# DLRM tower kernel: input loads, gather ordering, one-hot lookahead, weight splitting and the output store are rescheduled across engines

A Trainium2 kernel in raw Bass, reviewed for correctness before it was run.

## The reference

~~~python
import numpy as np
import jax
import jax.numpy as jnp
def _softmax(x, axis=-1):
    return jax.nn.softmax(x, axis=axis)
def _gelu(x):
    return jax.nn.gelu(x, approximate=True)
def _silu(x):
    return jax.nn.silu(x)
def _sigmoid(x):
    return jax.nn.sigmoid(x)
def _layernorm(x, axis=-1, eps=1e-05):
    m = jnp.mean(x, axis=axis, keepdims=True)
    v = jnp.var(x, axis=axis, keepdims=True)
    return (x - m) / jnp.sqrt(v + eps)
def _scatter_add(tgt, idx, src, axis=0):
    return tgt.at[idx].add(src)
def _segment_sum(src, seg, n):
    return jax.ops.segment_sum(src, seg, n)
kernel_name = 'mk_dlrm_tower_d1_rec_r8_1a6e3d'
def setup_inputs(seed: int=0):
    np.random.seed(seed)
    _w = jnp.asarray
    def _rec_inputs():
        import jax
        import jax.numpy as jnp
        _tk = jax.random.key(seed)
        ids = jnp.stack([jax.random.randint(jax.random.fold_in(_tk, 200 + f), (2048,), 0, v, jnp.int32) for f, v in enumerate([1250, 1250, 1000, 1000, 1000, 1000, 1250, 125000, 12500, 1000, 1250, 12500, 1000, 1250, 12500, 1250, 12500, 1000, 12500, 12500, 12500, 1000, 1250, 1250, 1000, 1000])], axis=1)
        tbl_0 = 0.05 * jax.random.normal(jax.random.fold_in(_tk, 500 + 0), (1250, 128), jnp.float32)
        tbl_1 = 0.05 * jax.random.normal(jax.random.fold_in(_tk, 500 + 1), (1250, 128), jnp.float32)
        tbl_2 = 0.05 * jax.random.normal(jax.random.fold_in(_tk, 500 + 2), (1000, 128), jnp.float32)
        tbl_3 = 0.05 * jax.random.normal(jax.random.fold_in(_tk, 500 + 3), (1000, 128), jnp.float32)
        tbl_4 = 0.05 * jax.random.normal(jax.random.fold_in(_tk, 500 + 4), (1000, 128), jnp.float32)
        tbl_5 = 0.05 * jax.random.normal(jax.random.fold_in(_tk, 500 + 5), (1000, 128), jnp.float32)
        tbl_6 = 0.05 * jax.random.normal(jax.random.fold_in(_tk, 500 + 6), (1250, 128), jnp.float32)
        tbl_7 = 0.05 * jax.random.normal(jax.random.fold_in(_tk, 500 + 7), (125000, 128), jnp.float32)
        tbl_8 = 0.05 * jax.random.normal(jax.random.fold_in(_tk, 500 + 8), (12500, 128), jnp.float32)
        tbl_9 = 0.05 * jax.random.normal(jax.random.fold_in(_tk, 500 + 9), (1000, 128), jnp.float32)
        tbl_10 = 0.05 * jax.random.normal(jax.random.fold_in(_tk, 500 + 10), (1250, 128), jnp.float32)
        tbl_11 = 0.05 * jax.random.normal(jax.random.fold_in(_tk, 500 + 11), (12500, 128), jnp.float32)
        tbl_12 = 0.05 * jax.random.normal(jax.random.fold_in(_tk, 500 + 12), (1000, 128), jnp.float32)
        tbl_13 = 0.05 * jax.random.normal(jax.random.fold_in(_tk, 500 + 13), (1250, 128), jnp.float32)
        tbl_14 = 0.05 * jax.random.normal(jax.random.fold_in(_tk, 500 + 14), (12500, 128), jnp.float32)
        tbl_15 = 0.05 * jax.random.normal(jax.random.fold_in(_tk, 500 + 15), (1250, 128), jnp.float32)
        tbl_16 = 0.05 * jax.random.normal(jax.random.fold_in(_tk, 500 + 16), (12500, 128), jnp.float32)
        tbl_17 = 0.05 * jax.random.normal(jax.random.fold_in(_tk, 500 + 17), (1000, 128), jnp.float32)
        tbl_18 = 0.05 * jax.random.normal(jax.random.fold_in(_tk, 500 + 18), (12500, 128), jnp.float32)
        tbl_19 = 0.05 * jax.random.normal(jax.random.fold_in(_tk, 500 + 19), (12500, 128), jnp.float32)
        tbl_20 = 0.05 * jax.random.normal(jax.random.fold_in(_tk, 500 + 20), (12500, 128), jnp.float32)
        tbl_21 = 0.05 * jax.random.normal(jax.random.fold_in(_tk, 500 + 21), (1000, 128), jnp.float32)
        tbl_22 = 0.05 * jax.random.normal(jax.random.fold_in(_tk, 500 + 22), (1250, 128), jnp.float32)
        tbl_23 = 0.05 * jax.random.normal(jax.random.fold_in(_tk, 500 + 23), (1250, 128), jnp.float32)
        tbl_24 = 0.05 * jax.random.normal(jax.random.fold_in(_tk, 500 + 24), (1000, 128), jnp.float32)
        tbl_25 = 0.05 * jax.random.normal(jax.random.fold_in(_tk, 500 + 25), (1000, 128), jnp.float32)
        _rk = jax.random.fold_in(_tk, 7)
        r_dense_x = -0.000514642 + 1.00011 * jax.random.normal(jax.random.fold_in(_rk, 101), (2048, 128), jnp.float32)
        W_top1 = 0.0456912 * jax.random.normal(jax.random.fold_in(_tk, 801), (479, 512), jnp.float32)
        W_top2 = 0.0441942 * jax.random.normal(jax.random.fold_in(_tk, 802), (512, 256), jnp.float32)
        W_top3 = 0.0625 * jax.random.normal(jax.random.fold_in(_tk, 803), (256, 1), jnp.float32)
        b_top1 = jnp.zeros((512,), jnp.float32)
        b_top2 = jnp.zeros((256,), jnp.float32)
        return (r_dense_x, ids, tbl_0, tbl_1, tbl_2, tbl_3, tbl_4, tbl_5, tbl_6, tbl_7, tbl_8, tbl_9, tbl_10, tbl_11, tbl_12, tbl_13, tbl_14, tbl_15, tbl_16, tbl_17, tbl_18, tbl_19, tbl_20, tbl_21, tbl_22, tbl_23, tbl_24, tbl_25, W_top1, b_top1, W_top2, b_top2, W_top3)
    r_dense_x, ids, tbl_0, tbl_1, tbl_2, tbl_3, tbl_4, tbl_5, tbl_6, tbl_7, tbl_8, tbl_9, tbl_10, tbl_11, tbl_12, tbl_13, tbl_14, tbl_15, tbl_16, tbl_17, tbl_18, tbl_19, tbl_20, tbl_21, tbl_22, tbl_23, tbl_24, tbl_25, W_top1, b_top1, W_top2, b_top2, W_top3 = _rec_inputs()
    def _L0_rec_setup():
        import jax, jax.numpy as jnp
        import numpy as np
        F = 26
        D = 128
        B = 2048
        _TRIU_I, _TRIU_J = np.triu_indices(F + 1, k=1)
        _TRIU_I = jnp.asarray(_TRIU_I)
        _TRIU_J = jnp.asarray(_TRIU_J)
        key = jax.random.key(seed)
        k1, k2 = jax.random.split(key)
        sparse_x = jax.random.normal(k1, (B, F, D), dtype=jnp.float32)
        dense_x = jax.random.normal(k2, (B, D), dtype=jnp.float32)
        return {'sparse_x': sparse_x, 'dense_x': dense_x}
    _L0_rec_all = _L0_rec_setup()
    _L0_rec_in = {k: v for k, v in _L0_rec_all.items() if k in ()}
    del _L0_rec_all
    return {'r_dense_x': r_dense_x, 'ids': ids, 'tbl_0': tbl_0, 'tbl_1': tbl_1, 'tbl_2': tbl_2, 'tbl_3': tbl_3, 'tbl_4': tbl_4, 'tbl_5': tbl_5, 'tbl_6': tbl_6, 'tbl_7': tbl_7, 'tbl_8': tbl_8, 'tbl_9': tbl_9, 'tbl_10': tbl_10, 'tbl_11': tbl_11, 'tbl_12': tbl_12, 'tbl_13': tbl_13, 'tbl_14': tbl_14, 'tbl_15': tbl_15, 'tbl_16': tbl_16, 'tbl_17': tbl_17, 'tbl_18': tbl_18, 'tbl_19': tbl_19, 'tbl_20': tbl_20, 'tbl_21': tbl_21, 'tbl_22': tbl_22, 'tbl_23': tbl_23, 'tbl_24': tbl_24, 'tbl_25': tbl_25, 'W_top1': W_top1, 'b_top1': b_top1, 'W_top2': W_top2, 'b_top2': b_top2, 'W_top3': W_top3}
def reference(r_dense_x, ids, tbl_0, tbl_1, tbl_2, tbl_3, tbl_4, tbl_5, tbl_6, tbl_7, tbl_8, tbl_9, tbl_10, tbl_11, tbl_12, tbl_13, tbl_14, tbl_15, tbl_16, tbl_17, tbl_18, tbl_19, tbl_20, tbl_21, tbl_22, tbl_23, tbl_24, tbl_25, W_top1, b_top1, W_top2, b_top2, W_top3):
    import jax
    import jax.numpy as jnp
    def _L0_rec_ref(sparse_x, dense_x):
        import jax, jax.numpy as jnp
        import numpy as np
        F = 26
        D = 128
        B = 2048
        _TRIU_I, _TRIU_J = np.triu_indices(F + 1, k=1)
        _TRIU_I = jnp.asarray(_TRIU_I)
        _TRIU_J = jnp.asarray(_TRIU_J)
        combined = jnp.concatenate([sparse_x, dense_x[:, None, :]], axis=1)
        interact = jnp.einsum('bfd,bgd->bfg', combined, combined)
        return interact[:, _TRIU_I, _TRIU_J]
    e = jnp.stack([tbl_0[ids[:, 0]], tbl_1[ids[:, 1]], tbl_2[ids[:, 2]], tbl_3[ids[:, 3]], tbl_4[ids[:, 4]], tbl_5[ids[:, 5]], tbl_6[ids[:, 6]], tbl_7[ids[:, 7]], tbl_8[ids[:, 8]], tbl_9[ids[:, 9]], tbl_10[ids[:, 10]], tbl_11[ids[:, 11]], tbl_12[ids[:, 12]], tbl_13[ids[:, 13]], tbl_14[ids[:, 14]], tbl_15[ids[:, 15]], tbl_16[ids[:, 16]], tbl_17[ids[:, 17]], tbl_18[ids[:, 18]], tbl_19[ids[:, 19]], tbl_20[ids[:, 20]], tbl_21[ids[:, 21]], tbl_22[ids[:, 22]], tbl_23[ids[:, 23]], tbl_24[ids[:, 24]], tbl_25[ids[:, 25]]], axis=1)
    z = _L0_rec_ref(e, r_dense_x)
    z = z.reshape(z.shape[0], -1)
    h = jnp.concatenate([z, r_dense_x], axis=1)
    h = jnp.maximum(h @ W_top1 + b_top1, 0.0)
    h = jnp.maximum(h @ W_top2 + b_top2, 0.0)
    y = h @ W_top3
    return y
_drawn_inputs = setup_inputs
def setup_inputs(seed=0):
    import zlib
    import numpy as np
    out = dict(_drawn_inputs(seed))
    spreads = {'b_top1': (0.0, 0.1), 'b_top2': (0.0, 0.1)}
    factors = {}
    for name, (base, spread) in spreads.items():
        noise = np.random.default_rng([zlib.crc32(name.encode()), seed]).standard_normal(out[name].shape)
        drawn = base * np.exp(spread * noise) if base else spread * noise
        out[name] = jnp.asarray(drawn.astype(out[name].dtype))
    for name, factor in factors.items():
        out[name] = (out[name] * factor).astype(out[name].dtype)
    return out
~~~

## The kernel before

This version passed the check below.

~~~python
import concourse.bass as bass
from concourse import mybir
from contextlib import ExitStack
def dlrm_tower_kernel(nc, x, ids, ids_t, gathered, held, w1, b1, w2, b2, w3, out):
    fp32 = mybir.dt.float32
    f32r = mybir.dt.float32r
    i32 = mybir.dt.int32
    u32 = mybir.dt.uint32
    ALU = mybir.AluOpType
    ACT = mybir.ActivationFunctionType
    B, D = x.shape
    NG, NH = len(gathered), len(held)
    F = NG + 1 + NH
    DENSE = NG
    TILE = 128
    UNIT = 2
    UNITS = 2
    UC = UNIT * TILE
    COLS = UNITS * UC
    TURNS = B // COLS
    FP = 32
    S = 4
    BANK = 512
    GB = 4
    BATCHES = UC // S // GB
    GROUPS = COLS // S
    PAIRS = F * (F - 1) // 2
    ZC = 3
    ZR = PAIRS // ZC
    H1, H2 = w1.shape[1], w2.shape[1]
    N1, N2 = H1 // 128, H2 // 128
    ROWS = held[0][1].shape[0]
    HC = -(-ROWS // 128)
    HR = ROWS // HC
    BANKS = [(f, min(4, NG - f)) for f in range(0, NG, 4)]
    NB = len(BANKS)
    MID = [(j, min(4, F - j)) for j in range(0, F, 4)]
    NM = len(MID)
    MA, MV = (NM + 1) // 2, NM // 2
    assert NM == 7 and N1 == 4 and N2 == 2 and ZC * ZR == PAIRS and HC * HR == ROWS
    def merged(*spans):
        at = [(start + (end - start) * (n + 0.5) / len(steps), m, n, step)
              for m, (steps, start, end) in enumerate(spans) for n, step in enumerate(steps)]
        return [step for *_, step in sorted(at)]
    def steps(u, later):
        mid, z, l1, l2, l3 = ([(kind, k) for k in range(n)] if later else []
                              for kind, n in (("mid", NM), ("z", ZC), ("l1", N1), ("l2", N2), ("l3", 1)))
        rows = [("rows", w) for w in range(UNIT * NB)]
        held = [("held", o) for o in range(NH)]
        gram = [("gram", b) for b in range(BATCHES)]
        half = BATCHES // UNIT
        out = [("hot", 0), ("hot", 1)]
        first, last = (mid + z, l1) if u == 0 else (l2, l3)
        for step in merged((rows[:NB], 0, 0.5), (held, 0.1, 1), (first, 0.05, 0.6), (last, 0.65, 1)):
            out.append(step)
            if step[0] == "held" and step[1] + 2 < NH:
                out.append(("hot", step[1] + 2))
        out.append(("dense", 0))
        out += merged((rows[NB:], 0, 0.9), (gram[:half], 0.1, 1))
        return out + gram[half:]
    banks = [(u, *step) for u in range(UNITS) for step in steps(u, False)
             if step[0] in ("rows", "held", "dense")]
    NE = len(banks)
    nth = {bank: e for e, bank in enumerate(banks)}
    rings = {"in": [b for b in banks if b[1] != "held"], "held": [b for b in banks if b[1] == "held"]}
    slot_of, before = {}, {}
    for ring in rings.values():
        assert len(ring) % 2 == 0
        for r, bank in enumerate(ring):
            slot_of[bank] = r % 2
            before[bank] = (ring[r - 2], -1 if r < 2 else 0)
    def by_vector(kind, k):
        return kind == "rows" and k >= NB and k % 2 == 0
    act_nth, dve_nth = {}, {}
    for bank in banks:
        if not by_vector(*bank[1:]):
            act_nth[bank] = len(act_nth)
        if by_vector(*bank[1:]) or bank[1] == "dense":
            dve_nth[bank] = len(dve_nth)
    NA, NV = len(act_nth), len(dve_nth)
    mix_order = [("mid", m) for m in range(NM)] + [("z", c) for c in range(ZC)] + \
        [("l1", n) for n in range(N1)] + [("l2", n) for n in range(N2)] + [("l3", 0)]
    mix = {what: n % 2 for n, what in enumerate(mix_order)}
    ctx = ExitStack()
    with ctx:
        def sb(name, shape, dt):
            return ctx.enter_context(nc.sbuf_tensor(name, shape, dt))
        def sem(name):
            return ctx.enter_context(nc.semaphore(name))
        sizes = [GROUPS * F * 4, 2 * N1 * COLS * 4, (2 + N2) * COLS * 4]
        at_gram = -(-nc.sbuf_base // 32) * 32
        sb("shared", [128, sum(sizes) // 4], fp32)
        idx = sb("idx", [128, UNIT, NG + NH], i32)
        emb = sb("emb", [128, UNIT, NG, D], fp32)
        dense = sb("dense", [128, UNIT, D], fp32)
        ident = sb("ident", [128, 128], fp32)
        row_ids = sb("row_ids", [HR, HC], i32)
        ids_row = sb("ids_row", [HR, 2, UC], i32)
        hot = sb("hot", [HR, 2, HC, UC], f32r)
        held_h = sb("held_h", [HR, NH, HC, D], f32r)
        held_l = sb("held_l", [HR, NH, HC, D], f32r)
        feat = sb("feat", [128, UC, FP], fp32)
        feat_v = feat[:, :, :].rearrange("d b f -> d f b")
        den_h = sb("den_h", [128, S, GROUPS], f32r)
        den_l = sb("den_l", [128, S, GROUPS], f32r)
        y = sb("y", [1, COLS], fp32)
        w1z_h = sb("w1z_h", [ZR, ZC, H1], f32r)
        w1z_l = sb("w1z_l", [ZR, ZC, H1], f32r)
        w1d_h = sb("w1d_h", [128, H1], f32r)
        w1d_l = sb("w1d_l", [128, H1], f32r)
        w2_h = sb("w2_h", [128, N1, H2], f32r)
        w2_l = sb("w2_l", [128, N1, H2], f32r)
        w3_sb = sb("w3_sb", [128, N2], fp32)
        b1_sb = sb("b1_sb", [128, N1], fp32)
        b2_sb = sb("b2_sb", [128, N2], fp32)
        at_h1, at_tri, at_end = (at_gram + sum(sizes[:n]) for n in (1, 2, 3))
        placed = [at_gram, at_end]
        def place(name, shape, dt, at):
            size = 4
            for n in shape[1:]:
                size *= n
            assert placed[0] <= at and at + size <= placed[1]
            return nc.alloc_sbuf_tensor_at(name, shape, dt, offset=at)
        gram = place("gram", [128, GROUPS, F], fp32, at_gram)
        z_h = place("z_h", [ZR, ZC, COLS], f32r, at_gram)
        z_l = place("z_l", [ZR, ZC, COLS], f32r, at_gram + ZC * COLS * 4)
        h1_h = place("h1_h", [128, N1, COLS], f32r, at_h1)
        h1_l = place("h1_l", [128, N1, COLS], f32r, at_h1 + N1 * COLS * 4)
        tri = place("tri", [128, S, PAIRS], fp32, at_tri)
        h1_x = place("h1_x", [128, 2, COLS], fp32, at_tri)
        h2 = place("h2", [128, N2, COLS], fp32, at_tri + 2 * COLS * 4)
        held_raw = place("held_raw", [HR, NH, HC, D], fp32, at_gram)
        w1z_raw = sb("w1z_raw", [ZR, ZC, H1], fp32)
        w1d_raw = sb("w1d_raw", [128, H1], fp32)
        w2_raw = sb("w2_raw", [128, N1, H2], fp32)
        def ps(name, shape):
            return ctx.enter_context(nc.psum_tensor(name, shape, fp32))
        ps_in = ps("ps_in", [128, 2, BANK])
        ps_held = ps("ps_held", [128, 2, BANK])
        ps_gram = ps("ps_gram", [128, 2, BANK])
        ps_mix = ps("ps_mix", [128, 2, BANK])
        ids_in = [sem(f"ids_in{h}") for h in range(UNIT)]
        rows_in = [[sem(f"rows_in{h}_{w}") for w in range(NB)] for h in range(UNIT)]
        ids_row_in = [sem(f"ids_row_in{p}") for p in range(2)]
        dense_in = sem("dense_in")
        tile_begun = sem("tile_begun")
        held_in = [sem(f"held_in{o}") for o in range(NH)]
        weights_in = sem("weights_in")
        small_in = sem("small_in")
        cleared = sem("cleared")
        numbered = sem("numbered")
        held_high = sem("held_high")
        held_split = sem("held_split")
        w_high = sem("w_high")
        w_split = sem("w_split")
        hot_made = sem("hot_made")
        bank_full = sem("bank_full")
        act_out = sem("act_out")
        dve_out = sem("dve_out")
        gram_done = sem("gram_done")
        gram_act = sem("gram_act")
        gram_dve = sem("gram_dve")
        mid_done = sem("mid_done")
        mid_act = sem("mid_act")
        mid_dve = sem("mid_dve")
        z_done = sem("z_done")
        z_high = sem("z_high")
        z_low = sem("z_low")
        l1_done = sem("l1_done")
        h1_full = sem("h1_full")
        h1_high = sem("h1_high")
        h1_low = sem("h1_low")
        l2_done = sem("l2_done")
        h2_made = sem("h2_made")
        l3_done = sem("l3_done")
        y_made = sem("y_made")
        y_out = sem("y_out")
        block = ctx.enter_context(nc.Block())
        def reached(eng, s, value):
            if not isinstance(value, int) or value > 0:
                eng.wait_ge(s, value)
        def copied_out(eng, i, *bank):
            if bank in dve_nth:
                reached(eng, dve_out, i * NV + dve_nth[bank] + 1)
            else:
                reached(eng, act_out, i * NA + act_nth[bank] + 1)
        def mids_out(eng, j):
            eng.wait_ge(mid_act, (j + 1) * MA)
            eng.wait_ge(mid_dve, (j + 1) * MV)
        def mid_columns(m):
            first, count = MID[m]
            src = ps_mix[:, mix["mid", m], :].rearrange("p (j s f) -> p j s f", j=4, s=S)
            return [(tri[:, :, b * (b - 1) // 2:b * (b + 1) // 2], src[:, b - first, :, 0:b])
                    for b in range(max(first, 1), first + count)]
        BY_ACT = range(0, 3)
        BY_DVE = range(3, S)
        def products_out(eng, banks):
            reached(eng, gram_act, banks)
            reached(eng, gram_dve, banks)
        def own_block(k, s):
            src = ps_gram[s * FP:(s + 1) * FP, k % 2, 0:GB * S * F] \
                .rearrange("p (g s j) -> p g s j", g=GB, s=S)[:, :, s, :]
            return gram[s * FP:(s + 1) * FP, k * GB:(k + 1) * GB, :], src
        def feature_bank(u, kind, k):
            if kind == "rows":
                h, (first, n) = k // NB, BANKS[k % NB]
                src = ps_in[:, slot_of[u, kind, k], 0:n * TILE].rearrange("d (f b) -> d f b", f=n)
                return src, slice(first, first + n), slice(h * TILE, (h + 1) * TILE)
            if kind == "held":
                return ps_held[:, slot_of[u, kind, k], 0:UC].unsqueeze(1), slice(DENSE + 1 + k, DENSE + 2 + k), \
                    slice(0, UC)
            return ps_in[:, slot_of[u, kind, k], 0:UC].unsqueeze(1), slice(DENSE, DENSE + 1), slice(0, UC)
        def dense_cols(u):
            src = ps_in[:, slot_of[u, "dense", 0], 0:UC].rearrange("d (g s) -> d s g", s=S)
            return src, slice(u * (UC // S), (u + 1) * (UC // S))
        @block.sync
        def _(sp):
            def weights():
                sp.dma_start(w1z_raw[:], w1[0:PAIRS, :].rearrange("(c p) n -> p c n", p=ZR)).then_inc(weights_in, 16)
                sp.dma_start(w1d_raw[:], w1[PAIRS:PAIRS + D, :]).then_inc(weights_in, 16)
                sp.dma_start(w2_raw[:], w2.rearrange("(c p) n -> p c n", p=128)).then_inc(weights_in, 16)
                sp.dma_start(w3_sb[:], w3[:, :]).then_inc(small_in, 16)
                sp.dma_start(b1_sb[:], b1[:, :]).then_inc(small_in, 16)
                sp.dma_start(b2_sb[:], b2[:, :]).then_inc(small_in, 16)
            def loads(i, u):
                n = i * UNITS + u
                for h in range(UNIT):
                    copied_out(sp, i - (u == 0), (u - 1) % UNITS, "rows", (h + 1) * NB - 1)
                    sp.dma_start(idx[:, h, :], ids[bass.ds((n * UNIT + h) * TILE, TILE), :]).then_inc(ids_in[h], 16)
                copied_out(sp, i - (u == 0), (u - 1) % UNITS, "dense", 0)
                sp.dma_start(dense[:], x[bass.ds(n * UC, UC), :].rearrange("(h p) d -> p h d", p=TILE)
                             ).then_inc(dense_in, 16)
                for o in range(NH):
                    if isinstance(i, int) and u == 0 and o == 3:
                        weights()
                    reached(sp, hot_made, n * NH + o - (0 if NH % 2 and o == 0 else 1))
                    column = held[o][0]
                    sp.dma_start(ids_row[:, o % 2, :],
                                 ids_t[column:column + 1, bass.ds(n * UC, UC)].to_broadcast([HR, UC])
                                 ).then_inc(ids_row_in[o % 2], 16)
            def store(j):
                reached(sp, y_made, j + 1)
                sp.dma_start(out[0:1, bass.ds(j * COLS, COLS)], y[0:1, :]).then_inc(y_out, 16)
            for u in range(UNITS):
                loads(0, u)
            with sp.Fori(1, TURNS) as i:
                for u in range(UNITS):
                    loads(i, u)
                store(i - 1)
            store(TURNS - 1)
            sp.wait_ge(y_out, 16 * TURNS)
        @block.gpsimd
        def _(pool):
            nc.gpsimd.iota(row_ids[:], pattern=[[HR, HC]], base=0, channel_multiplier=1).then_inc(numbered, 1)
            pool.wait_ge(cleared, 1)
            nc.gpsimd.affine_select(out=ident[:], in_=ident[:], compare_op=ALU.not_equal, fill=1.0, base=0,
                                    pattern=[[-1, 128]], channel_multiplier=1).then_inc(numbered, 1)
            def gather(i):
                for u in range(UNITS):
                    for h in range(UNIT):
                        pool.wait_ge(ids_in[h], 16 * (i * UNITS + u + 1))
                        pool.sem_inc(tile_begun, 1)
                        for f, (column, table) in enumerate(gathered):
                            pool.indirect_dma_start(
                                emb[:, h, f, :], None, table,
                                bass.IndirectOffsetOnAxis(ap=idx[:, h, column:column + 1].bitcast(u32), axis=0),
                            ).then_inc(rows_in[h][f // 4], 16)
            gather(0)
            with pool.Fori(1, TURNS) as i:
                gather(i)
        @block.tensor
        def _(pe):
            def features(i, u, kind, k):
                bank = (u, kind, k)
                n = i * UNITS + u
                former, turn_before = before[bank]
                copied_out(pe, i + turn_before, *former)
                if kind == "rows":
                    h, w = k // NB, k % NB
                    first, count = BANKS[w]
                    pe.wait_ge(rows_in[h][w], 16 * count * (n + 1))
                    for f in range(count):
                        ins = nc.tensor.transpose(ps_in[:, slot_of[bank], f * TILE:(f + 1) * TILE],
                                                  emb[:, h, first + f, :], ident[:])
                elif kind == "held":
                    pe.wait_ge(hot_made, n * NH + k + 1)
                    if isinstance(i, int) and u == 0:
                        pe.wait_ge(held_split, k + 1)
                    for c in range(HC):
                        for part in (held_h, held_l):
                            ins = nc.tensor.matmul(ps_held[:, slot_of[bank], 0:UC], part[:, k, c, :], hot[:, k % 2, c, :],
                                                   start=c == 0 and part is held_h,
                                                   stop=c == HC - 1 and part is held_l)
                else:
                    pe.wait_ge(dense_in, 16 * (n + 1))
                    for h in range(UNIT):
                        ins = nc.tensor.transpose(ps_in[:, slot_of[bank], h * TILE:(h + 1) * TILE],
                                                  dense[:, h, :], ident[:])
                ins.then_inc(bank_full, 1)
            def products(i, u, b):
                if b % (BATCHES // UNIT) == 0:
                    h = b // (BATCHES // UNIT)
                    tile = [bank for bank in banks if bank[0] == u][:NB + NH + 1 + h * NB]
                    pe.wait_ge(act_out, i * NA + max(act_nth[x] for x in tile if x in act_nth) + 1)
                    pe.wait_ge(dve_out, i * NV + max(dve_nth[x] for x in tile if x in dve_nth) + 1)
                k = u * BATCHES + b
                products_out(pe, i * UNITS * BATCHES + k - 1)
                for g in range(GB):
                    b0 = (b * GB + g) * S
                    ins = nc.tensor.matmul(ps_gram[:, k % 2, g * S * F:(g + 1) * S * F],
                                           feat[:, b0:b0 + S, :], feat[:, b0:b0 + S, 0:F],
                                           start=True, stop=True)
                ins.then_inc(gram_done, 1)
            def layer(o, terms, done, needs=None):
                for n, (w, v) in enumerate(terms):
                    if needs and n in needs:
                        pe.wait_ge(*needs[n])
                    ins = nc.tensor.matmul(o, w, v, start=n == 0, stop=n == len(terms) - 1)
                ins.then_inc(done, 1)
            def later(j, kind, k):
                o = ps_mix[:, mix[kind, k], :]
                if kind == "mid":
                    if k == 0:
                        products_out(pe, (j + 1) * UNITS * BATCHES)
                    if k >= 2 and k % 2:
                        pe.wait_ge(mid_dve, j * MV + k // 2)
                    elif k >= 2:
                        pe.wait_ge(mid_act, j * MA + k // 2)
                    first, count = MID[k]
                    for c in range(count):
                        ins = nc.tensor.transpose(o[:, c * 128:(c + 1) * 128], gram[:, :, first + c], ident[:])
                    ins.then_inc(mid_done, 1)
                elif kind == "z":
                    if k == 0:
                        mids_out(pe, j)
                    if k >= 2:
                        pe.wait_ge(z_low, j * ZC + k - 1)
                    for s in range(S):
                        ins = nc.tensor.transpose(o[:ZR, s * GROUPS:(s + 1) * GROUPS],
                                                  tri[:, s, k * ZR:(k + 1) * ZR], ident[:])
                    ins.then_inc(z_done, 1)
                elif kind == "l1":
                    if k >= 2:
                        pe.wait_ge(h1_high, j * N1 + k - 1)
                    else:
                        pe.wait_ge(z_low, j * ZC + k + 2)
                    n = slice(k * 128, (k + 1) * 128)
                    layer(o, [(w1d_h[:, n], den_h[:, :, :]), (w1d_h[:, n], den_l[:, :, :]),
                              (w1d_l[:, n], den_h[:, :, :])]
                          + [t for c in range(ZC) for t in ((w1z_h[:, c, n], z_h[:, c, :]),
                                                            (w1z_h[:, c, n], z_l[:, c, :]),
                                                            (w1z_l[:, c, n], z_h[:, c, :]))], l1_done,
                          {3: (z_low, j * ZC + 1), 6: (z_low, j * ZC + 2), 9: (z_low, j * ZC + 3)} if k == 0 else None)
                elif kind == "l2":
                    pe.wait_ge(h1_low, j * N1 + N1 - 1 + k)
                    n = slice(k * 128, (k + 1) * 128)
                    layer(o, [t for c in range(N1) for t in ((w2_h[:, c, n], h1_h[:, c, :]),
                                                             (w2_h[:, c, n], h1_l[:, c, :]),
                                                             (w2_l[:, c, n], h1_h[:, c, :]))], l2_done,
                          {9: (h1_low, (j + 1) * N1)} if k == 0 else None)
                else:
                    pe.wait_ge(h2_made, (j + 1) * N2)
                    layer(o[0:1, :], [(w3_sb[:, c:c + 1], h2[:, c, :]) for c in range(N2)], l3_done)
            def turn(i, after):
                for u in range(UNITS):
                    for kind, k in steps(u, after):
                        if kind in ("rows", "held", "dense"):
                            features(i, u, kind, k)
                        elif kind == "gram":
                            products(i, u, k)
                        elif kind != "hot":
                            later(i - 1, kind, k)
                if after:
                    pe.wait_ge(y_made, i)
            pe.wait_ge(numbered, 2)
            pe.wait_ge(cleared, 2)
            turn(0, False)
            pe.wait_ge(w_split, 3)
            pe.wait_ge(small_in, 48)
            with pe.Fori(1, TURNS) as i:
                turn(i, True)
            for kind, k in mix_order:
                later(TURNS - 1, kind, k)
        @block.scalar
        def _(act):
            for o, (_, table) in enumerate(held):
                act.dma_start(held_raw[:, o, :, :], table.rearrange("(c p) d -> p c d", p=HR)
                              ).then_inc(held_in[o], 16)
            def table_high(o):
                act.wait_ge(held_in[o], 16)
                nc.scalar.copy(held_h[:, o, :, :], held_raw[:, o, :, :]).then_inc(held_high, 1)
            def weights_high():
                act.wait_ge(weights_in, 48)
                nc.scalar.copy(w1z_h[:], w1z_raw[:]).then_inc(w_high, 1)
                nc.scalar.copy(w1d_h[:], w1d_raw[:]).then_inc(w_high, 1)
                nc.scalar.copy(w2_h[:], w2_raw[:]).then_inc(w_high, 1)
            def features(i, u, kind, k):
                bank = (u, kind, k)
                if bank not in act_nth:
                    return
                act.wait_ge(bank_full, i * NE + nth[bank] + 1)
                if kind == "dense":
                    src, g = dense_cols(u)
                    nc.scalar.copy(den_h[:, :, g], src)
                src, f, b = feature_bank(u, kind, k)
                nc.scalar.copy(feat_v[:, f, b], src).then_inc(act_out, 1)
            def products(i, u, b):
                k = u * BATCHES + b
                act.wait_ge(gram_done, i * UNITS * BATCHES + k + 1)
                for s in BY_ACT:
                    ins = nc.scalar.copy(*own_block(k, s))
                ins.then_inc(gram_act, 1)
            def later(j, kind, k):
                src = ps_mix[:, mix[kind, k], :]
                if kind == "mid":
                    if k % 2 == 0:
                        act.wait_ge(mid_done, j * NM + k + 1)
                        for to, of in mid_columns(k):
                            ins = nc.scalar.copy(to, of)
                        ins.then_inc(mid_act, 1)
                elif kind == "z":
                    act.wait_ge(z_done, j * ZC + k + 1)
                    nc.scalar.copy(z_h[:, k, :], src[:ZR, :]).then_inc(z_high, 1)
                elif kind == "l1":
                    act.wait_ge(h1_full, j * N1 + k + 1)
                    nc.scalar.activation(h1_h[:, k, :], src, ACT.Relu, bias=b1_sb[:, k:k + 1]).then_inc(h1_high, 1)
                elif kind == "l2":
                    act.wait_ge(l2_done, j * N2 + k + 1)
                    nc.scalar.activation(h2[:, k, :], src, ACT.Relu, bias=b2_sb[:, k:k + 1]).then_inc(h2_made, 1)
            def turn(i, after):
                for u in range(UNITS):
                    for kind, k in steps(u, after):
                        if kind in ("rows", "held", "dense"):
                            features(i, u, kind, k)
                        elif kind == "gram":
                            products(i, u, k)
                        elif kind != "hot":
                            later(i - 1, kind, k)
                        elif not after and u == 0:
                            table_high(k)
                    if not after and u == 0:
                        weights_high()
            turn(0, False)
            act.wait_ge(small_in, 48)
            with act.Fori(1, TURNS) as i:
                turn(i, True)
            for kind, k in mix_order:
                later(TURNS - 1, kind, k)
        @block.vector
        def _(dve):
            nc.vector.memset(ident[:], 0.0).then_inc(cleared, 1)
            nc.vector.memset(feat_v[:, F:FP, :], 0.0).then_inc(cleared, 1)
            def table_low(o):
                dve.wait_ge(held_high, o + 1)
                nc.vector.tensor_tensor(held_l[:, o, :, :], held_raw[:, o, :, :], held_h[:, o, :, :].bitcast(fp32),
                                        ALU.subtract).then_inc(held_split, 1)
            def weights_low():
                dve.wait_ge(w_high, 3)
                nc.vector.tensor_tensor(w1z_l[:], w1z_raw[:], w1z_h[:].bitcast(fp32), ALU.subtract).then_inc(w_split, 1)
                nc.vector.tensor_tensor(w1d_l[:], w1d_raw[:], w1d_h[:].bitcast(fp32), ALU.subtract).then_inc(w_split, 1)
                nc.vector.tensor_tensor(w2_l[:], w2_raw[:], w2_h[:].bitcast(fp32), ALU.subtract).then_inc(w_split, 1)
            def one_hot(i, u, o):
                n = i * UNITS + u
                uses = len(range(o % 2, NH, 2))
                dve.wait_ge(ids_row_in[o % 2], 16 * (n * uses + o // 2 + 1))
                if o >= 2:
                    reached(dve, bank_full, i * NE + nth[u, "held", o - 2] + 1)
                else:
                    last = NH - 2 + o if NH % 2 == 0 else NH - 1 - o
                    reached(dve, bank_full, (i - (u == 0)) * NE + nth[(u - 1) % UNITS, "held", last] + 1)
                nc.vector.tensor_tensor(hot[:, o % 2, :, :], bass.AP(ids_row, (o % 2) * UC, [[2 * UC, HR], [0, HC], [1, UC]]),
                                        bass.AP(row_ids, 0, [[HC, HR], [1, HC], [0, UC]]),
                                        ALU.is_equal).then_inc(hot_made, 1)
            def features(i, u, kind, k):
                bank = (u, kind, k)
                if bank not in dve_nth:
                    return
                if kind == "dense":
                    dve.wait_ge(act_out, i * NA + act_nth[bank] + 1)
                    src, g = dense_cols(u)
                    nc.vector.tensor_tensor(den_l[:, :, g], src, den_h[:, :, g].bitcast(fp32), ALU.subtract
                                            ).then_inc(dve_out, 1)
                else:
                    dve.wait_ge(bank_full, i * NE + nth[bank] + 1)
                    src, f, b = feature_bank(u, kind, k)
                    nc.vector.tensor_copy(feat_v[:, f, b], src).then_inc(dve_out, 1)
            def products(i, u, b):
                k = u * BATCHES + b
                dve.wait_ge(gram_done, i * UNITS * BATCHES + k + 1)
                for s in BY_DVE:
                    ins = nc.vector.tensor_copy(*own_block(k, s))
                ins.then_inc(gram_dve, 1)
            def h1_lower(j, k):
                dve.wait_ge(h1_high, j * N1 + k + 1)
                dve.wait_ge(h1_full, j * N1 + k + 1)
                nc.vector.tensor_tensor(h1_l[:, k, :], h1_x[:, k % 2, :], h1_h[:, k, :].bitcast(fp32),
                                        ALU.subtract).then_inc(h1_low, 1)
            def later(j, kind, k):
                src = ps_mix[:, mix[kind, k], :]
                if kind == "mid" and k % 2:
                    dve.wait_ge(mid_done, j * NM + k + 1)
                    for to, of in mid_columns(k):
                        ins = nc.vector.tensor_copy(to, of)
                    ins.then_inc(mid_dve, 1)
                elif kind == "z":
                    dve.wait_ge(z_high, j * ZC + k + 1)
                    nc.vector.tensor_tensor(z_l[:, k, :], src[:ZR, :], z_h[:, k, :].bitcast(fp32),
                                            ALU.subtract).then_inc(z_low, 1)
                elif kind == "l1":
                    dve.wait_ge(l1_done, j * N1 + k + 1)
                    if k >= 2:
                        dve.wait_ge(h1_low, j * N1 + k - 1)
                    nc.vector.tensor_scalar(h1_x[:, k % 2, :], src, b1_sb[:, k:k + 1], 0.0, ALU.add, ALU.max
                                            ).then_inc(h1_full, 1)
                    if k >= 1:
                        h1_lower(j, k - 1)
                    if k == N1 - 1:
                        h1_lower(j, k)
                elif kind == "l3":
                    dve.wait_ge(l3_done, j + 1)
                    nc.vector.tensor_copy(y[0:1, :].rearrange("o (g s) -> o s g", s=S),
                                          src[0:1, :].rearrange("o (s g) -> o s g", s=S)).then_inc(y_made, 1)
            def turn(i, after):
                for u in range(UNITS):
                    for kind, k in steps(u, after):
                        if kind == "hot":
                            one_hot(i, u, k)
                            if not after and u == 0:
                                table_low(k)
                        elif kind in ("rows", "held", "dense"):
                            features(i, u, kind, k)
                        elif kind == "gram":
                            products(i, u, k)
                        else:
                            later(i - 1, kind, k)
                    if not after and u == 0:
                        weights_low()
                if after:
                    dve.wait_ge(y_out, 16 * i)
            dve.wait_ge(numbered, 1)
            turn(0, False)
            dve.wait_ge(small_in, 48)
            with dve.Fori(1, TURNS) as i:
                turn(i, True)
            for kind, k in mix_order:
                later(TURNS - 1, kind, k)
HELD = 7
def kernel(**inputs):
    import numpy as _np
    import concourse.bacc as _bacc
    from concourse import mybir as _mybir
    from concourse.bass_utils import run_bass_kernel_spmd as _run
    lay = {name: _np.asarray(a) for name, a in inputs.items()}
    nt = lay["ids"].shape[1]
    fewest = min(lay[f"tbl_{t}"].shape[0] for t in range(nt))
    held = [t for t in range(nt) if lay[f"tbl_{t}"].shape[0] == fewest][:HELD]
    gathered = [t for t in range(nt) if t not in held]
    place = gathered + [nt] + held
    row = {}
    for a in range(nt + 1):
        for b in range(a + 1, nt + 1):
            row[a, b] = len(row)
    order = [row[tuple(sorted((place[a], place[b])))] for b in range(nt + 1) for a in range(b)]
    order += list(range(len(row), lay["W_top1"].shape[0]))
    lay["W_top1"] = lay["W_top1"][order]
    lay["ids_t"] = lay["ids"].T
    for name in ("b_top1", "b_top2", "W_top3"):
        lay[name] = lay[name].reshape(-1, 128).T
    nc = _bacc.Bacc("TRN2", target_bir_lowering=False, num_devices=1)
    arrays, ap = {}, {}
    for name, a in lay.items():
        a = _np.ascontiguousarray(a)
        arrays[f"in_{name}"] = a
        ap[name] = nc.dram_tensor(f"in_{name}", a.shape, _mybir.dt.from_np(a.dtype), kind="ExternalInput").ap()
    rows = lay["r_dense_x"].shape[0]
    out = nc.dram_tensor("out_y", (1, rows), _mybir.dt.float32, kind="ExternalOutput").ap()
    dlrm_tower_kernel(nc, ap["r_dense_x"], ap["ids"], ap["ids_t"], [(t, ap[f"tbl_{t}"]) for t in gathered],
                      [(t, ap[f"tbl_{t}"]) for t in held], ap["W_top1"], ap["b_top1"], ap["W_top2"],
                      ap["b_top2"], ap["W_top3"], out)
    r = _run(nc, [arrays], core_ids=[0])
    return r.results[0]["out_y"].reshape(rows, 1)
~~~

## The change

The change removes start-up and between-unit stalls. Index tiles get one buffer and one semaphore per unit, so they load a whole turn ahead. Row, dense and index buffers are released as soon as TensorE has transposed them, and not after the PSUM copies. The first two one-hot matrices of the second unit are built during the first unit's Gram batches, the weight split is cut into six pieces spread over turn 0's last batches, held tables load three ahead, and ScalarE issues the output store.

~~~diff
--- before.py
+++ after.py
@@ -41,24 +41,24 @@
     def merged(*spans):
         at = [(start + (end - start) * (n + 0.5) / len(steps), m, n, step)
               for m, (steps, start, end) in enumerate(spans) for n, step in enumerate(steps)]
         return [step for *_, step in sorted(at)]
+    half = BATCHES // UNIT
     def steps(u, later):
         mid, z, l1, l2, l3 = ([(kind, k) for k in range(n)] if later else []
                               for kind, n in (("mid", NM), ("z", ZC), ("l1", N1), ("l2", N2), ("l3", 1)))
         rows = [("rows", w) for w in range(UNIT * NB)]
         held = [("held", o) for o in range(NH)]
         gram = [("gram", b) for b in range(BATCHES)]
-        half = BATCHES // UNIT
-        out = [("hot", 0), ("hot", 1)]
+        out = [("hot", 0), ("hot", 1)] if u == 0 else []
         first, last = (mid + z, l1) if u == 0 else (l2, l3)
         for step in merged((rows[:NB], 0, 0.5), (held, 0.1, 1), (first, 0.05, 0.6), (last, 0.65, 1)):
             out.append(step)
             if step[0] == "held" and step[1] + 2 < NH:
                 out.append(("hot", step[1] + 2))
         out.append(("dense", 0))
         out += merged((rows[NB:], 0, 0.9), (gram[:half], 0.1, 1))
-        return out + gram[half:]
+        return out + merged((gram[half:], 0, 1), ([("next hot", 0), ("next hot", 1)] if u + 1 < UNITS else [], 0, 0.8))
     banks = [(u, *step) for u in range(UNITS) for step in steps(u, False)
              if step[0] in ("rows", "held", "dense")]
     NE = len(banks)
     nth = {bank: e for e, bank in enumerate(banks)}
@@ -89,9 +89,9 @@
             return ctx.enter_context(nc.semaphore(name))
         sizes = [GROUPS * F * 4, 2 * N1 * COLS * 4, (2 + N2) * COLS * 4]
         at_gram = -(-nc.sbuf_base // 32) * 32
         sb("shared", [128, sum(sizes) // 4], fp32)
-        idx = sb("idx", [128, UNIT, NG + NH], i32)
+        idx = sb("idx", [128, UNITS, UNIT, NG + NH], i32)
         emb = sb("emb", [128, UNIT, NG, D], fp32)
         dense = sb("dense", [128, UNIT, D], fp32)
         ident = sb("ident", [128, 128], fp32)
         row_ids = sb("row_ids", [HR, HC], i32)
@@ -132,15 +132,18 @@
         held_raw = place("held_raw", [HR, NH, HC, D], fp32, at_gram)
         w1z_raw = sb("w1z_raw", [ZR, ZC, H1], fp32)
         w1d_raw = sb("w1d_raw", [128, H1], fp32)
         w2_raw = sb("w2_raw", [128, N1, H2], fp32)
+        weight_parts = [tuple(w[:, c, :] for w in (w1z_raw, w1z_h, w1z_l)) for c in range(ZC)]
+        weight_parts += [tuple(w[:] for w in (w1d_raw, w1d_h, w1d_l))]
+        weight_parts += [tuple(w[:, c:c + 2, :] for w in (w2_raw, w2_h, w2_l)) for c in range(0, N1, 2)]
         def ps(name, shape):
             return ctx.enter_context(nc.psum_tensor(name, shape, fp32))
         ps_in = ps("ps_in", [128, 2, BANK])
         ps_held = ps("ps_held", [128, 2, BANK])
         ps_gram = ps("ps_gram", [128, 2, BANK])
         ps_mix = ps("ps_mix", [128, 2, BANK])
-        ids_in = [sem(f"ids_in{h}") for h in range(UNIT)]
+        ids_in = [[sem(f"ids_in{u}_{h}") for h in range(UNIT)] for u in range(UNITS)]
         rows_in = [[sem(f"rows_in{h}_{w}") for w in range(NB)] for h in range(UNIT)]
         ids_row_in = [sem(f"ids_row_in{p}") for p in range(2)]
         dense_in = sem("dense_in")
         tile_begun = sem("tile_begun")
@@ -221,35 +224,38 @@
                 sp.dma_start(w2_raw[:], w2.rearrange("(c p) n -> p c n", p=128)).then_inc(weights_in, 16)
                 sp.dma_start(w3_sb[:], w3[:, :]).then_inc(small_in, 16)
                 sp.dma_start(b1_sb[:], b1[:, :]).then_inc(small_in, 16)
                 sp.dma_start(b2_sb[:], b2[:, :]).then_inc(small_in, 16)
-            def loads(i, u):
+            def load_idx(i, u):
                 n = i * UNITS + u
                 for h in range(UNIT):
-                    copied_out(sp, i - (u == 0), (u - 1) % UNITS, "rows", (h + 1) * NB - 1)
-                    sp.dma_start(idx[:, h, :], ids[bass.ds((n * UNIT + h) * TILE, TILE), :]).then_inc(ids_in[h], 16)
-                copied_out(sp, i - (u == 0), (u - 1) % UNITS, "dense", 0)
+                    reached(sp, bank_full, (i - 1) * NE + nth[u, "rows", (h + 1) * NB - 1] + 1)
+                    sp.dma_start(idx[:, u, h, :], ids[bass.ds((n * UNIT + h) * TILE, TILE), :]
+                                 ).then_inc(ids_in[u][h], 16)
+            def load_rest(i, u):
+                n = i * UNITS + u
+                reached(sp, bank_full, (i - (u == 0)) * NE + nth[(u - 1) % UNITS, "dense", 0] + 1)
                 sp.dma_start(dense[:], x[bass.ds(n * UC, UC), :].rearrange("(h p) d -> p h d", p=TILE)
                              ).then_inc(dense_in, 16)
                 for o in range(NH):
-                    if isinstance(i, int) and u == 0 and o == 3:
+                    if isinstance(i, int) and i == 0 and u == 0 and o == 3:
                         weights()
                     reached(sp, hot_made, n * NH + o - (0 if NH % 2 and o == 0 else 1))
                     column = held[o][0]
                     sp.dma_start(ids_row[:, o % 2, :],
                                  ids_t[column:column + 1, bass.ds(n * UC, UC)].to_broadcast([HR, UC])
                                  ).then_inc(ids_row_in[o % 2], 16)
-            def store(j):
-                reached(sp, y_made, j + 1)
-                sp.dma_start(out[0:1, bass.ds(j * COLS, COLS)], y[0:1, :]).then_inc(y_out, 16)
             for u in range(UNITS):
-                loads(0, u)
+                load_idx(0, u)
+            load_rest(0, 0)
             with sp.Fori(1, TURNS) as i:
                 for u in range(UNITS):
-                    loads(i, u)
-                store(i - 1)
-            store(TURNS - 1)
-            sp.wait_ge(y_out, 16 * TURNS)
+                    load_idx(i, u)
+                    if u + 1 < UNITS:
+                        load_rest(i - 1, u + 1)
+                    else:
+                        load_rest(i, 0)
+            load_rest(TURNS - 1, UNITS - 1)
         @block.gpsimd
         def _(pool):
             nc.gpsimd.iota(row_ids[:], pattern=[[HR, HC]], base=0, channel_multiplier=1).then_inc(numbered, 1)
             pool.wait_ge(cleared, 1)
@@ -257,14 +263,16 @@
                                     pattern=[[-1, 128]], channel_multiplier=1).then_inc(numbered, 1)
             def gather(i):
                 for u in range(UNITS):
                     for h in range(UNIT):
-                        pool.wait_ge(ids_in[h], 16 * (i * UNITS + u + 1))
+                        reached(pool, bank_full,
+                                (i - (u == 0)) * NE + nth[(u - 1) % UNITS, "rows", (h + 1) * NB - 1] + 1)
+                        pool.wait_ge(ids_in[u][h], 16 * (i + 1))
                         pool.sem_inc(tile_begun, 1)
                         for f, (column, table) in enumerate(gathered):
                             pool.indirect_dma_start(
                                 emb[:, h, f, :], None, table,
-                                bass.IndirectOffsetOnAxis(ap=idx[:, h, column:column + 1].bitcast(u32), axis=0),
+                                bass.IndirectOffsetOnAxis(ap=idx[:, u, h, column:column + 1].bitcast(u32), axis=0),
                             ).then_inc(rows_in[h][f // 4], 16)
             gather(0)
             with pool.Fori(1, TURNS) as i:
                 gather(i)
@@ -367,34 +375,42 @@
                         if kind in ("rows", "held", "dense"):
                             features(i, u, kind, k)
                         elif kind == "gram":
                             products(i, u, k)
-                        elif kind != "hot":
+                        elif "hot" not in kind:
                             later(i - 1, kind, k)
                 if after:
                     pe.wait_ge(y_made, i)
             pe.wait_ge(numbered, 2)
             pe.wait_ge(cleared, 2)
             turn(0, False)
-            pe.wait_ge(w_split, 3)
+            pe.wait_ge(w_split, len(weight_parts))
             pe.wait_ge(small_in, 48)
             with pe.Fori(1, TURNS) as i:
                 turn(i, True)
             for kind, k in mix_order:
                 later(TURNS - 1, kind, k)
         @block.scalar
         def _(act):
-            for o, (_, table) in enumerate(held):
-                act.dma_start(held_raw[:, o, :, :], table.rearrange("(c p) d -> p c d", p=HR)
-                              ).then_inc(held_in[o], 16)
+            def load_table(o):
+                if o < NH:
+                    act.dma_start(held_raw[:, o, :, :], held[o][1].rearrange("(c p) d -> p c d", p=HR)
+                                  ).then_inc(held_in[o], 16)
+            AHEAD = 3
+            for o in range(AHEAD):
+                load_table(o)
             def table_high(o):
+                load_table(o + AHEAD)
                 act.wait_ge(held_in[o], 16)
                 nc.scalar.copy(held_h[:, o, :, :], held_raw[:, o, :, :]).then_inc(held_high, 1)
-            def weights_high():
-                act.wait_ge(weights_in, 48)
-                nc.scalar.copy(w1z_h[:], w1z_raw[:]).then_inc(w_high, 1)
-                nc.scalar.copy(w1d_h[:], w1d_raw[:]).then_inc(w_high, 1)
-                nc.scalar.copy(w2_h[:], w2_raw[:]).then_inc(w_high, 1)
+            def weights_high(n):
+                if n == 0:
+                    act.wait_ge(weights_in, 48)
+                raw, high, _ = weight_parts[n]
+                nc.scalar.copy(high, raw).then_inc(w_high, 1)
+            def store(j):
+                act.wait_ge(y_made, j + 1)
+                act.dma_start(out[0:1, bass.ds(j * COLS, COLS)], y[0:1, :]).then_inc(y_out, 16)
             def features(i, u, kind, k):
                 bank = (u, kind, k)
                 if bank not in act_nth:
                     return
@@ -433,33 +449,36 @@
                         if kind in ("rows", "held", "dense"):
                             features(i, u, kind, k)
                         elif kind == "gram":
                             products(i, u, k)
-                        elif kind != "hot":
+                            if not after and u == UNITS - 1 and 0 <= k - half < len(weight_parts):
+                                weights_high(k - half)
+                            if after and u == UNITS - 1 and k == 0:
+                                store(i - 1)
+                        elif "hot" not in kind:
                             later(i - 1, kind, k)
-                        elif not after and u == 0:
+                        elif kind == "hot" and not after and u == 0:
                             table_high(k)
-                    if not after and u == 0:
-                        weights_high()
             turn(0, False)
             act.wait_ge(small_in, 48)
             with act.Fori(1, TURNS) as i:
                 turn(i, True)
             for kind, k in mix_order:
                 later(TURNS - 1, kind, k)
+            store(TURNS - 1)
+            act.wait_ge(y_out, 16 * TURNS)
         @block.vector
         def _(dve):
             nc.vector.memset(ident[:], 0.0).then_inc(cleared, 1)
             nc.vector.memset(feat_v[:, F:FP, :], 0.0).then_inc(cleared, 1)
             def table_low(o):
                 dve.wait_ge(held_high, o + 1)
                 nc.vector.tensor_tensor(held_l[:, o, :, :], held_raw[:, o, :, :], held_h[:, o, :, :].bitcast(fp32),
                                         ALU.subtract).then_inc(held_split, 1)
-            def weights_low():
-                dve.wait_ge(w_high, 3)
-                nc.vector.tensor_tensor(w1z_l[:], w1z_raw[:], w1z_h[:].bitcast(fp32), ALU.subtract).then_inc(w_split, 1)
-                nc.vector.tensor_tensor(w1d_l[:], w1d_raw[:], w1d_h[:].bitcast(fp32), ALU.subtract).then_inc(w_split, 1)
-                nc.vector.tensor_tensor(w2_l[:], w2_raw[:], w2_h[:].bitcast(fp32), ALU.subtract).then_inc(w_split, 1)
+            def weights_low(n):
+                dve.wait_ge(w_high, n + 1)
+                raw, high, low = weight_parts[n]
+                nc.vector.tensor_tensor(low, raw, high.bitcast(fp32), ALU.subtract).then_inc(w_split, 1)
             def one_hot(i, u, o):
                 n = i * UNITS + u
                 uses = len(range(o % 2, NH, 2))
                 dve.wait_ge(ids_row_in[o % 2], 16 * (n * uses + o // 2 + 1))
@@ -526,16 +545,18 @@
                         if kind == "hot":
                             one_hot(i, u, k)
                             if not after and u == 0:
                                 table_low(k)
+                        elif kind == "next hot":
+                            one_hot(i, u + 1, k)
                         elif kind in ("rows", "held", "dense"):
                             features(i, u, kind, k)
                         elif kind == "gram":
                             products(i, u, k)
+                            if not after and u == UNITS - 1 and 0 <= k - half < len(weight_parts):
+                                weights_low(k - half)
                         else:
                             later(i - 1, kind, k)
-                    if not after and u == 0:
-                        weights_low()
                 if after:
                     dve.wait_ge(y_out, 16 * i)
             dve.wait_ge(numbered, 1)
             turn(0, False)
~~~

## The check

The check is the build for the chip, then a run in the instruction-level simulator with its race detector on. The run must end, and the outputs must be finite and agree with the reference within bounds. The ways it can end:

A. it passes
B. a data race: two accesses to the same memory (SBUF, PSUM or DRAM) that nothing orders, a PSUM bank conflict among them
C. a semaphore race: a wait that different increments can meet, or an increment or clear that is not ordered with a wait and can change what the wait sees
D. deadlock or hang: instructions wait on each other for ever, whether the build finds the cycle, the simulator stops, or the run times out
E. NaN or inf turns up in an output or on the way
F. wrong values: finite, but they differ from the reference by more than the check allows
G. a read of memory that was never written or still holds another tile's data, or an access out of bounds
H. the build refuses the kernel: no space, an operand or instruction that the hardware rules do not allow, or a check of the builder such as low-precision accumulation
I. the chip stops the program with an error

## The review, before the run

Constants: NG=19, NH=7, F=27, NB=5, BATCHES=16, half=8, TURNS=4, UNITS=2. NE=36 banks per turn, and `bank_full` ends at 144.

**`emb` reuse.** The old protection was indirect, through the index loads. Now Pool waits itself: `(i - (u == 0)) * NE + nth[(u - 1) % UNITS, "rows", (h + 1) * NB - 1] + 1`. TensorE raises that count after the last transpose of half h in the previous unit, having already waited on every `rows_in[h][w]`. Transposes are the only readers of `emb`. For i=0, u=0 the value is at most 0 and `reached` skips it. `rows_in` cannot be raised early for the next unit.

**`idx`.** `load_idx(i, u)` waits for the last rows bank of (i-1, u, h), so all gathers that read the slot have landed. `ids_in[u][h]` has one load in flight, and Pool's `16 * (i + 1)` matches one load per turn.

**`dense`.** The load waits for the previous unit's dense bank in `bank_full`. TensorE is the only reader and waits on `dense_in` first, so one load is in flight at a time.

**SP sequence.** The prologue issues idx(0,0), idx(0,1) and rest(0,0). Trips 1 to 3 issue idx(i,0), rest(i-1,1), idx(i,1) and rest(i,0), and the tail issues rest(3,1). Each of the eight units is loaded once. `weights()` fires only at i=0, u=0, o=3.

**One-hot order.** DVE makes hot 0..6 for unit 0, then "next hot" 0 and 1, then hot 2..6 for unit 1, so `hot_made` still equals n*7+o+1. The merge puts next hot 0 after gram 9 and next hot 1 after gram 12. They reuse slots last read by held 6 and held 5, and `one_hot` waits for both. `ids_row` o=0 and o=1 of unit n each wait for `hot_made` 7n, so neither needs a next hot first.

**Deadlock.** The doubtful chain is DVE's next hot 0 in turn i. It needs rest(i,1), which sits behind load_idx(i+1,0) on SP. That load needs rows bank 9 of (i,0), which precedes gram 8 on every engine. In the last turn rest(3,1) is outside the loop with no later index load before it. There is no cycle.

**Output store.** ScalarE waits for `y_made` i after gram 0 of unit 1. The l3 step lies at 0.825 of the earlier merged section, so DVE and TensorE reach it first. DVE still waits for `y_out` 16*i at turn end before rewriting `y`. Only one store is in flight, and the final wait is 64.

**Weights.** Six parts are handled at gram 8..13 of unit 1. ScalarE waits for `weights_in` 48 at part 0, DVE waits for `w_high` n+1, and TensorE waits for `w_split` 6. The slices cover all three w1z chunks, w1d and both halves of w2. The raw weight buffers have their own space.

**Held tables.** Tables 0..2 load first and table o+3 is issued in `table_high(o)`; the `o < NH` guard stops at 6. `held_raw` overlaps `gram` and `h1`. Gram batches wait for `act_out` and `dve_out` of the dense bank, which follows all seven `table_high` and `table_low` steps, so the overlay stays safe.

**Dispatch.** TensorE and ScalarE skip both kinds with `"hot" not in kind`. DVE handles "next hot" explicitly. The bank order built from `steps(u, False)` is unchanged.

**Feature and PSUM reuse.** TensorE still issues all Gram batches of a unit before the next unit's transposes, so `feat` is not overwritten early. PSUM slot waits are unchanged.

**Space.** This deserves the least trust. Named SBUF buffers total about 211,488 bytes per partition after `idx` doubles to 416. The Trainium skill's SBUF page gives about 208 KiB usable, 212,992 bytes. That leaves about 1.5 KB for whatever the builder reserves below `sbuf_base`, and the earlier version was only some 200 bytes smaller.

**Numerics.** The high/low split and accumulation order are unchanged.

A 89%, B 3%, C 1%, D 2%, E 0.5%, F 1%, G 0.5%, H 2.5%, I 0.5%

Forecast: A

## The result

The version passed the check.

## Which parts matter

Each of these was run through the same check:

- the change without its part at lines 225 to 251 (from `def loads(i, u):`) of the kernel before: was refused by the build ("AssertionError: in_.size() = 3328, out.size() = 6656 in_.shape = (128, 26), out.shape = (128, 2, 26) /   line 595, in kernel: dlrm_tower_kernel(nc, ap["r_dense_x"], ap["ids"], ap["ids_t"], [(t, ap[f"tbl_{t}"]) for t in gathered], /   line 219, in dlrm_tower_kernel: @block.sync")

## Why

The version passed, so every access the simulator saw was ordered and the values met the bounds. What follows is read from the code. The one partial run was refused by the build and tested none of these waits.

**`emb`.** Index tiles now load a turn ahead, so their arrival no longer shows that `emb` is free. Pool therefore waits on `(i - (u == 0)) * NE + nth[(u - 1) % UNITS, "rows", (h + 1) * NB - 1] + 1`. Each unit has 18 banks, `nth[0, "rows", 4]` is 7 and `nth[0, "rows", 9]` is 17. Gathers for unit 1 of turn i thus wait for 36i+8 and 36i+18, the counts TensorE reaches after its last transposes of each half. Without this wait, new rows could land under those transposes (not run).

**`idx` and `ids_in`.** The prologue issues the index loads of both units with no wait between them. Each has its own slot and its own `ids_in[u][h]`, and Pool waits for `16 * (i + 1)`. Had both units kept one semaphore per half, increments from two loads in flight could together have met one wait. The Trainium skill's page "DMA: Bandwidth & Descriptors" warns of exactly this (not run).

**`dense`.** Only TensorE reads it, so `bank_full` of the previous dense bank is enough to release it; waiting for the PSUM copies was stricter than needed.

**One-hot lookahead.** In DVE's code, "next hot" 0 of turn i stands after gram 9. Its `ids_row` load is in `load_rest(i, 1)`, which SP reaches only after `load_idx(i + 1, 0)`, or in the tail for the last turn. That index load needs `bank_full` 36i+18, raised by TensorE at rows 9, which its code places before gram 6. DVE waits for SP, SP for TensorE, and TensorE needs nothing from DVE beyond steps DVE has passed.

Had the lookahead stood before DVE's rows 6 copy, it would have closed a ring: TensorE's rows 8 needs the PSUM slot of rows 6, so rows 9 would never come (not run).

**Table split.** In turn 0 `held_raw` shares bytes with `gram`. ScalarE's test `elif kind == "hot" and not after and u == 0` keeps "next hot" out of `table_high`. With the old `elif not after and u == 0`, "next hot" 0 would have copied `held_raw` table 0 into `held_h` again after gram 0..9 had overwritten most of those bytes. It would also have reissued the load of table 3 over the end of `gram` (not run).

**Weights.** Three w1z slices, w1d and two w2 slices make six parts, handled at gram 8..13 of unit 1. TensorE waits for `len(weight_parts)`. The old count of 3 would by itself have covered only w1z; w1d and w2 would then have rested on other waits, such as that of mid 0 for `gram_dve` 32, which DVE raises after all six parts (not run).

**Store.** ScalarE waits for `y_made` i after gram 0 of unit 1. The l3 step lies in the section before it. DVE's `y_out` wait at the end of the turn keeps `y` from being rewritten early.

**The partial run.** With the old SP code kept, `idx[:, h, :]` became (128, 2, 26) against a source of (128, 26), giving `in_.size() = 3328, out.size() = 6656`. This shows that the SP code and the new `idx` shape go together, and nothing about the new waits. Whether each new wait is needed, and whether the schedule is faster, is not settled.

## On a chip

No run on a chip is shown, so whether the earlier loads and the moved store save time there, and whether the float32r high and low split keeps its accuracy, stay open. This rests on nothing shown beyond the simulator's pass.

## The review in hindsight

The forecast was right. Two steps carried it. The first was noticing that "The old protection was indirect, through the index loads" and then finding Pool's direct wait on `bank_full`. The second was the deadlock chain, worked out to "rows bank 9 of (i,0), which precedes gram 8 on every engine", with the tail case of `rest(3,1)` checked separately.

One line is inaccurate: "TensorE and ScalarE skip both kinds with `"hot" not in kind`". In turn 0, unit 0, ScalarE does act on "hot": it runs `table_high(k)`. What keeps "next hot" out is the separate test `kind == "hot"`, and the review never names it. As `held_raw` lies over `gram`, that test mattered more than the space count the review trusted least; the build accepted the space.

## What to carry to other kernels

When a load is moved ahead, list every buffer its old wait protected indirectly and find the new wait for each. When two loads can now be in flight together and a wait is for only one of them, give each its own semaphore, as the Trainium skill's page "DMA: Bandwidth & Descriptors" advises. When a buffer gains a dimension, check every access to it: the run with the old loads kept was refused on a shape mismatch.
